# A change to a kernel

A Trainium2 kernel in Tile for eight cores. Each change is traced through the code before it is run; then its result is given, and at the end why.

## The inputs

From the reference program:

~~~python
kernel_name = 'mk_perceiver_d1_seqx_r2_2c8477'
~~~

The reference program's inputs, by name, type and shape, before any split over the cores:

~~~text
x: bfloat16 [1, 512, 512]
ctx_1024: bfloat16 [1, 8192, 512]
L0_xattn_w_sim: bfloat16 [1536]
L0_xattn_b_sim: bfloat16 [1]
L0_xattn_W_qv: bfloat16 [2048, 512]
L0_xattn_b_qv: bfloat16 [512]
L0_attn_Wq: bfloat16 [512, 1024]
L0_attn_bq: bfloat16 [1024]
L0_attn_Wk: bfloat16 [512, 256]
L0_attn_bk: bfloat16 [256]
L0_attn_Wv: bfloat16 [512, 256]
L0_attn_bv: bfloat16 [256]
L0_attn_Wo: bfloat16 [1024, 512]
L0_attn_bo: bfloat16 [512]
L0_ffn_gate_w: bfloat16 [512, 8]
L0_ffn_sh_gate: bfloat16 [512, 1024]
L0_ffn_sh_up: bfloat16 [512, 1024]
L0_ffn_sh_down: bfloat16 [1024, 512]
L0_ffn_rt_gate: bfloat16 [8, 512, 1024]
L0_ffn_rt_up: bfloat16 [8, 512, 1024]
L0_ffn_rt_down: bfloat16 [8, 1024, 512]
~~~

## The kernel

This version passes the check below. Parts that the changes do not touch are left out, as marked.

~~~python
import numpy as np
import concourse.bass as bass
from concourse import mybir
from contextlib import ExitStack
AX = ("core_a", "core_b", "hbm")
GROUPS = [list(range(8))]
BF = mybir.dt.bfloat16
F32 = mybir.dt.float32
I32 = mybir.dt.int32
ACTF = mybir.ActivationFunctionType
ALU = mybir.AluOpType
AXX = mybir.AxisListType.X
CAP = 128
WARM0 = 8
def input_shard_spec():
    return {
        "ctx_1024": (None, AX, None),
        "L0_ffn_rt_gate": (AX, None, None),
        "L0_ffn_rt_up": (AX, None, None),
        "L0_ffn_rt_down": (AX, None, None),
    }
def _consts():
    p = np.arange(128)
    ident = np.eye(128, dtype=np.float32)
    e16 = (p[:, None] % 16 == np.arange(16)[None, :]).astype(np.float32)
    ustrict = (p[:, None] < p[None, :]).astype(np.float32)
    iota = np.broadcast_to(p[None, :].astype(np.float32), (128, 128)).copy()
    expand = np.zeros((128, 128), np.float32)
    for q in range(16):
        expand[q, q::16] = 1.0
    rot = np.zeros((128, 128), np.float32)
    for m in range(128):
        if m % 64 < 32:
            rot[m + 32, m] = -1.0
        else:
            rot[m - 32, m] = 1.0
    d = 64
# ... lines 38 to 40 left out
    for s in range(8):
        pos = np.array([c * 128 + s * 16 + q for c in range(4) for q in range(16)], np.float32)
        ang = (pos[:, None] * inv[None, :]).astype(np.float32)
        cs = np.concatenate([np.cos(ang), np.cos(ang)], -1).T
        sn = np.concatenate([np.sin(ang), np.sin(ang)], -1).T
# ... lines 46 to 52 left out
def kernel(tc, ins, outs):
# ... lines 54 to 59 left out
    c_f32 = nc.inline_tensor(np.concatenate([ident_n, e16_n], axis=1).astype(np.float32), name="c_f32")
    eid_n = np.broadcast_to(np.arange(8, dtype=np.float32)[:, None, None], (8, 128, 1))
    c_rope = nc.inline_tensor(np.concatenate([rope_n.reshape(8, 128, 256), eid_n], axis=2).copy(), name="c_rope")
    c_mask = nc.inline_tensor(mask_n.astype(b16), name="c_mask")
    pid = nc.sync.partition_id()
# ... lines 65 to 68 left out
    V, A, G = nc.vector, nc.scalar, nc.gpsimd
    st = ExitStack()
    ET = mybir.EngineType
    with st, tc.manual_schedule(engines={ET.PE, ET.Activation, ET.DVE, ET.SP}):
# ... lines 73 to 79 left out
        def S(name):
            return ps_s.tile([128, 512], F32, name=name, tag="s")
        def T(name, dt=BF):
            return ps_t.tile([128, 1024 if dt == BF else 512], dt, name=name, tag="t")
        def O(name):
            return ps_o.tile([128, 512], F32, name=name, tag="o")
        dma = nc.sync.dma_start
        xt = [p1.tile([128, 512], BF, name=f"xt{c}") for c in range(4)]
        ct = [p1.tile([128, 2, 512], BF, name=f"ct{j}") for j in range(4)]
        cv = ctx.rearrange("(p j) d -> p j d", j=8)
        identt = sb.tile([128, 128], BF, name="identt")
        w12 = sb.tile([12, 128], BF, name="w12")
        dma(out=xt[0][:], in_=x[0:128, :])
        dma(out=xt[1][:], in_=x[128:256, :])
        dma(out=identt[:], in_=c_id[:, :])
        dma(out=w12[:], in_=wsim.rearrange("(k p) -> k p", p=128))
# ... lines 96 to 100 left out
        wqv = p1.tile([128, 17, 512], BF, name="wqv")
        wv_v = ins["L0_xattn_W_qv"][:, :].rearrange("(c p) n -> p c n", p=128)
        G.memset(wqv[:, 16, :], 0.0)
        xo = sb.tile([64, 512], BF, name="xo")
        w1b = p1.tile([128, 512], BF, name="w1b")
        cf = sb.tile([128, 144], F32, name="cf")
        cbf = sb.tile([128, 528], BF, name="cbf")
        dma(out=wqv[:, 4:8, :], in_=wv_v[:, 4:8, :])
        for c in range(4):
            dma(out=xo[16 * c : 16 * c + 16, :], in_=x[bass.ds(pid * 16 + c * 128, 16), :])
        dma(out=wqv[:, 8:12, :], in_=wv_v[:, 8:12, :])
        dma(out=w1b[:], in_=wsim[0:512].partition_broadcast(128))
        dma(out=cf[:], in_=c_f32[:, :])
        dma(out=cbf[:], in_=c_bf[:, :])
        dma(out=wqv[:, 0:4, :], in_=wv_v[:, 0:4, :])
        dma(out=wqv[0:1, 16, :], in_=ins["L0_xattn_b_qv"][None, :])
        dma(out=wqv[:, 12:16, :], in_=wv_v[:, 12:16, :])
        wkk = sb.tile([128, 5, 256], BF, name="wkk")
        wvv = sb.tile([128, 5, 256], BF, name="wvv")
        wq = sb.tile([128, 5, 1024], BF, name="wq")
        wkr = sb.tile([128, 5, 256], BF, name="wkr")
        wqp = sb.tile([128, 5, 1024], BF, name="wqp")
        for t_, nm, bn in ((wkk, "L0_attn_Wk", "L0_attn_bk"), (wvv, "L0_attn_Wv", "L0_attn_bv")):
            G.memset(t_[:, 4, :], 0.0)
            dma(out=t_[:, 0:4, :], in_=ins[nm][:, :].rearrange("(c p) n -> p c n", p=128))
            dma(out=t_[0:1, 4, :], in_=ins[bn][None, :])
        rope = sb.tile([128, 257], F32, name="rope")
        dma(out=rope[:], in_=c_rope[bass.ds(pid, 1), :, :].rearrange("a p f -> (a p) f"))
        ropv = rope[:, 0:256].rearrange("p (k s t) -> p k s t", k=2, s=2)
        eid = rope[:, 256:257]
        mrow = sb.tile([128, 128], BF, name="mrow")
        dma(out=mrow[:], in_=c_mask[bass.ds(pid, 1), :, :].rearrange("a p f -> (a p) f"))
        gwb = sb.tile([128, 4, 8], BF, name="gwb")
        dma(out=gwb[:], in_=ins["L0_ffn_gate_w"][:, :].rearrange("(c p) n -> p c n", p=128), allow_slow_non_contiguous=True)
        G.memset(wq[:, 4, :], 0.0)
        dma(out=wq[:, 0:4, :], in_=ins["L0_attn_Wq"][:, :].rearrange("(c p) n -> p c n", p=128))
        dma(out=wq[0:1, 4, :], in_=ins["L0_attn_bq"][None, :])
        wo = sb.tile([128, 9, 512], BF, name="wo")
        G.memset(wo[:, 8, :], 0.0)
        shg = sb.tile([128, 4, 1024], BF, name="shg")
        shu = sb.tile([128, 4, 1024], BF, name="shu")
        shd = sb.tile([128, 8, 512], BF, name="shd")
        rtg = sb.tile([128, 4, 1024], BF, name="rtg")
        rtu = sb.tile([128, 4, 1024], BF, name="rtu")
        rtd = sb.tile([128, 8, 512], BF, name="rtd")
        def load_o():
            wo_v = ins["L0_attn_Wo"][:, :].rearrange("(b h g d) n -> h d b g n", b=2, h=2, g=4)
            for hh in range(2):
                for b in range(2):
                    dma(out=wo[64 * hh : 64 * hh + 64, 4 * b : 4 * b + 4, :], in_=wo_v[hh, :, b])
            dma(out=wo[0:1, 8, :], in_=ins["L0_attn_bo"][None, :])
        def load_m(t_, src):
            v = src.rearrange("(c p) n -> p c n", p=128)
            st_ = t_.shape[1] // 4
            for j in range(0, t_.shape[1], st_):
                dma(out=t_[:, j : j + st_], in_=v[:, j : j + st_])
# ... lines 157 to 165 left out
        ones = sb.tile([128, 128], BF, name="ones")
        V.memset(ones[:], 1.0)
        wrm = sb.tile([128, 512], BF, name="wrm")
        V.memset(wrm[:], 0.0)
        def warm(n, pool=None):
            w_ = T("warmt", F32) if pool == "t" else S("warm")
            for _ in range(n):
                mm(w_[:, 0:512], lhsT=wrm[:, 0:128], rhs=wrm[:], start=True, stop=True)
        warm(WARM0)
        onesd = sb.tile([128, 128], BF, name="onesd")
        V.memset(onesd[:], 1.0 / 512.0)
        onesf = sb.tile([128, 128], F32, name="onesf")
        V.memset(onesf[:], 1.0)
        epst = sb.tile([128, 1], F32, name="epst")
        V.memset(epst[:], 1e-5)
        wf = sb.tile([128, 3, 4], F32, name="wf")
        w2f, w3f = wf[:, 1, :], wf[:, 2, :]
        gwf = sb.tile([128, 4, 8], F32, name="gwf")
        G.tensor_copy(gwf[:], gwb[:])
        e64 = sb.tile([128, 4, 64], BF, name="e64")
# ... lines 186 to 188 left out
        def rstd(out, var, P):
            A.activation(out, var, ACTF.Ln, bias=epst[0:P, :])
            A.activation(out, out, ACTF.Exp, scale=-0.5)
        def ln_stat(src, P, name):
            b6 = wk.tile([P, 6], F32, name=name + "_b6", tag="b6")
            mv = sb.tile([P, 2], F32, name=name + "_mv")
            rs = sb.tile([P, 1], F32, name=name + "_rs")
            V.bn_stats(b6[:], src)
            V.bn_aggr(mv[:], b6[:])
            return mv, rs
        def ln_rs(st_, P=128):
            rstd(st_[1][:], st_[0][:, 1:2], P)
        def ln_norm(dst, src, st_):
            V.tensor_scalar(dst, src, st_[0][:, 0:1], st_[1][:, 0:1], op0=ALU.subtract, op1=ALU.mult)
        hc = [p1.tile([128, 512], BF, name=f"hc{c}") for c in range(4)]
        gT = [p1.tile([128, 4, 256], BF, name=f"gT{h}") for h in range(2)]
        cT = [p1.tile([128, 4, 512], BF, name=f"cT{h}") for h in range(2)]
        def ctx_transpose(j2, pool, engs):
            dst = cT[j2 // 2][:, :, (j2 % 2) * 256 : (j2 % 2) * 256 + 256]
            for q_ in range(2):
                t = pool[0].tile([128, 1024], BF, name="ctp", tag=pool[1])
                for d_ in range(2):
                    for jj in range(2):
                        nc.tensor.transpose(t[:, (d_ * 2 + jj) * 128 : (d_ * 2 + jj + 1) * 128], ct[j2][:, jj, (2 * q_ + d_) * 128 : (2 * q_ + d_) * 128 + 128], ident)
                engs[q_](dst[:, 2 * q_ : 2 * q_ + 2], t[:, 0:512].rearrange("p (d k) -> p d k", d=2))
        def hc_transpose(h):
            for q_ in range(2):
                t = (ps_o if h else ps_s).tile([128, 1024], BF, name="htp", tag="o" if h else "s")
# ... lines 217 to 220 left out
                for d_ in range(2):
                    dc = 2 * q_ + d_
                    if q_ == 0:
                        V.tensor_scalar(gT[h][:, dc, :], t[:, d_ * 256 : d_ * 256 + 256], w3f[:, dc : dc + 1], w2f[:, dc : dc + 1], op0=ALU.mult, op1=ALU.add)
                    else:
                        A.activation(gT[h][:, dc, :], t[:, d_ * 256 : d_ * 256 + 256], ACTF.Identity, scale=w3f[:, dc : dc + 1], bias=w2f[:, dc : dc + 1])
        nmh = sb.tile([128, 4, 2], F32, name="nmh")
        negm = sb.tile([128, 4], F32, name="negm")
        lsum = sb.tile([128, 4], F32, name="lsum")
        lsh = sb.tile([128, 4, 2], F32, name="lsh")
        sts, pts, pTs = {}, {}, {}
        def smax(c, h):
            V.tensor_reduce(nmh[:, c, h : h + 1], sts[c, h][:], axis=AXX, op=ALU.max, negate=True)
        def smm(c, h, red=True):
            s = sts[c, h] = O("s") if c == 2 else S("s")
            for dc in range(4):
                mm(s[:], lhsT=gT[c // 2][:, dc, (c % 2) * 128 : (c % 2) * 128 + 128], rhs=cT[h][:, dc, :], start=(dc == 0), stop=(dc == 3))
            if red:
                smax(c, h)
        def sexp(c):
            V.tensor_tensor(negm[:, c : c + 1], nmh[:, c, 0:1], nmh[:, c, 1:2], op=ALU.min)
            pts[c] = [wk.tile([128, 512], BF, name=f"pt{h}", tag=f"pt{h}") for h in range(2)]
            for h in range(2):
                A.activation(pts[c][h][:], sts[c, h][:], ACTF.Exp, bias=negm[:, c : c + 1], accum_out=lsh[:, c, h : h + 1])
        def ptrans(c):
            pTs[c] = []
            for h, eng in ((0, V.tensor_copy), (1, A.copy)):
                tp = T("ptp")
                for j in range(4):
                    nc.tensor.transpose(tp[:, j * 128 : j * 128 + 128], pts[c][h][:, j * 128 : j * 128 + 128], ident)
                pT = wk.tile([128, 4, 128], BF, name=f"pT{h}", tag=f"pT{h}", bufs=3)
                eng(pT[:].rearrange("p a b -> p (a b)"), tp[:, 0:512])
                pTs[c].append(pT)
        def pv(c, sl=slice(0, 512), pool=None):
            o = (pool or O)("o")
            for j in range(8):
                mm(o[:, 0 : sl.stop - sl.start], lhsT=pTs[c][j // 4][:, j % 4, :], rhs=ct[j // 2][:, j % 2, sl], start=(j == 0), stop=(j == 7))
            return o
        a1 = sb.tile([128, 4], F32, name="a1")
        def a1_dot(c):
            junk = wk.tile([128, 512], BF, name="junk", tag="junk")
            V.scalar_tensor_tensor(junk[:], hc[c][:], 1.0, w1b[:], op0=ALU.mult, op1=ALU.mult, accum_out=a1[:, c : c + 1])
        wqb = sb.tile([128, 12], BF, name="wqb")
        wob = sb.tile([128, 9], BF, name="wob")
        wqs = sb.tile([128, 12], F32, name="wqs")
        wos = sb.tile([128, 9], F32, name="wos")
        def fold_rows(w, n, name, after=None):
            f = p1.tile([128, n, 128], F32, name=name)
            if after is not None:
                G.tensor_copy(f[:, 0, 0:1], after)
            for j in range(0, n, 4):
                e = min(j + 4, n)
                G.tensor_tensor(f[:, j:e], w[:, j:e, 0:128], w[:, j:e, 128:256], op=ALU.add)
                for d in (256, 384):
                    G.tensor_tensor(f[:, j:e], f[:, j:e], w[:, j:e, d : d + 128], op=ALU.add)
            for d in (64, 32):
                G.tensor_tensor(f[:, :, 0:d], f[:, :, 0:d], f[:, :, d : 2 * d], op=ALU.add)
            return f
        def row_sum(w, k, dst):
            junk = wk.tile([128, 512], BF, name="junka", tag="junka")
            A.activation(junk[:], w[:, k, :], ACTF.Copy, accum_out=dst)
        def wo_sum(k):
            row_sum(wo, k, wos[:, k : k + 1])
        def reorder_q(b, h, eng):
            eng(
                wqp[:, :, b * 512 : b * 512 + 512].rearrange("p k (g h d) -> p k h g d", g=4, h=2)[:, :, h],
                wq[:, :, b * 512 + h * 256 : b * 512 + h * 256 + 256].rearrange("p k (g d) -> p k g d", g=4),
            )
        fq = fold_rows(wqv[:, 4:12, :], 8, "fq")
        pt_, po_, VC, AC = (ps_t, "t"), (ps_o, "o"), V.tensor_copy, A.copy
        s0 = ln_stat(xt[0][:], 128, "lx0")
        ln_rs(s0)
# ... lines 293 to 328 left out
        msend = sb.tile([128, 4], F32, name="msend")
        V.tensor_scalar_mul(msend[:], negm[:], -1.0)
        mall = sb.tile([128, 8, 4], F32, name="mall")
        with tc.collective(replica_groups=GROUPS, shared_outs=[mall[:]], sems=1) as cc:
            inc = cc.remote_dma_broadcast_einops(mall[:], msend[:], remote_sem=cc.sems[0], repeat="R p f -> S p R f")
            cc.wait_inc(cc.sems[0], inc, acquire=[mall[:]])
        a1_dot(0)
        a1_dot(1)
        V.tensor_copy(wo[0:1, 0, 0:1], mall[0:1, 0, 0:1])
        mg = sb.tile([128, 4], F32, name="mg")
        V.tensor_reduce(mg[:], mall[:].rearrange("p r c -> p c r"), axis=AXX, op=ALU.max)
        wgt = sb.tile([128, 4], F32, name="wgt")
# ... lines 341 to 343 left out
        dma(out=shg[:, 0:2], in_=shg_v[:, 0:2])
# ... lines 345 to 347 left out
        osA = p1.tile([128, 3, 516], BF, name="osA")
        osB = p1.tile([128, 1, 516], BF, name="osB")
        V.tensor_tensor(lsum[:], lsh[:, :, 0], lsh[:, :, 1], op=ALU.add)
        lw = sb.tile([128, 4], F32, name="lw")
        V.tensor_tensor(lw[:], lsum[:], wgt[:], op=ALU.mult)
        V.tensor_scalar_mul(osA[:, 0, 0:512], o0[:], wgt[:, 0:1])
        for os_, sl in ((osA, slice(0, 3)), (osB, slice(3, 4))):
            G.memset(os_[:, :, 514:516], 0.0)
            G.tensor_copy(os_[:, :, 512], lw[:, sl])
            G.tensor_tensor(os_[:, :, 513], lw[:, sl], os_[:, :, 512], op=ALU.subtract)
        so = ln_stat(xo[:], 64, "lo")
        for k in (13, 14, 15):
# ... lines 360 to 364 left out
        M = sb.tile([128, 4], F32, name="M")
        V.tensor_tensor(M[:], mg[:], a1[:], op=ALU.add)
        mx1 = sb.tile([128, 1], F32, name="mx1")
        V.tensor_reduce(mx1[:], M[:], axis=AXX, op=ALU.max)
        ln_rs(so, 64)
        V.tensor_reduce(wqs[:, 0:8], fq[:, :, 0:32], axis=AXX, op=ALU.add)
        A.activation(osA[:, 1, 0:512], o1[:], ACTF.Copy, scale=wgt[:, 1:2])
        for k in range(3):
# ... lines 373 to 375 left out
        V.tensor_scalar_mul(wqb[:], wqs[:], 1.0 / 512.0)
        o3a = pv(3, slice(0, 256))
        tm = T("mxT", F32)
        nc.tensor.transpose(tm[0:1, 0:128], mx1[:], identf)
        o3b = pv(3, slice(256, 384))
        o3c = pv(3, slice(384, 512), S)
        mxp = sb.tile([128, 1], F32, name="mxp")
        G.memset(mxp[:], 0.0)
        V.tensor_reduce(mxp[0:1, :], tm[0:1, 0:128], axis=AXX, op=ALU.max)
        hco = sb.tile([64, 512], BF, name="hco")
# ... lines 386 to 389 left out
        fT = sb.tile([128, 17, 64], BF, name="fT")
# ... lines 391 to 397 left out
        nmx = sb.tile([128, 1], F32, name="nmx")
        V.tensor_scalar_mul(nmx[:], t[:, 0:1], -1.0)
        eb = sb.tile([128, 4], BF, name="eb")
# ... lines 401 to 403 left out
        def mean1(ks, stop=False):
            for k in ks:
                mm(mps[:, 0:64], lhsT=wqb[:, k - 4 : k - 3].to_broadcast([128, 128]), rhs=fT[:, k, :], start=False, stop=(stop and k == ks[-1]), skip_group_check=True)
        for n in range(4):
            mm(x1h[n // 2][:, (n % 2) * 64 : (n % 2) * 64 + 64], lhsT=xo[:, n * 128 : n * 128 + 128], rhs=ident[0:64, 0:64], start=(n % 2 == 0), stop=False, skip_group_check=True)
        def x1_part(ks, last=False, ns=range(4)):
            for k in ks:
                for n in ns:
                    mm(x1h[n // 2][:, (n % 2) * 64 : (n % 2) * 64 + 64], lhsT=wqv[:, k, n * 128 : n * 128 + 128], rhs=fT[:, k, :], start=False, stop=(last and k == ks[-1]), skip_group_check=True)
        x1_part([16, 0])
        orA = p1.tile([128, 3, 516], BF, name="orA")
        orB = p1.tile([128, 1, 516], BF, name="orB")
        with tc.collective(replica_groups=GROUPS, shared_outs=[orA[:], orB[:]], sems=2) as cc:
            SZ = {"S": 8, "R": 8, "q": 16}
            incA = cc.remote_dma_broadcast_einops(orA[:], osA[:], remote_sem=cc.sems[0], rearrange="R (S q) c f -> S (R q) c f", sizes=SZ)
            incB = cc.remote_dma_broadcast_einops(orB[:], osB[:], remote_sem=cc.sems[1], rearrange="R (S q) c f -> S (R q) c f", sizes=SZ)
            cc.wait_inc(cc.sems[0], incA, acquire=[orA[:]])
            cc.wait_inc(cc.sems[1], incB, acquire=[orB[:]])
        hqp = [T("hq", F32), S("hq3")]
        rl = sb.tile([128, 64], F32, name="rl")
        def hq_mm(cs):
            for c in cs:
                or_ = orB[:, 0] if c == 3 else orA[:, c]
                hq = hqp[c // 3]
                for u_ in range(2):
                    mm(hq[:, 256 + 16 * c : 272 + 16 * c], lhsT=or_[:, 512 + u_ : 513 + u_].to_broadcast([128, 128]), rhs=e16, start=(u_ == 0), stop=(u_ == 1))
                for dc in range(4):
                    mm(hq[:, dc * 64 + c * 16 : dc * 64 + c * 16 + 16], lhsT=or_[:, dc * 128 : dc * 128 + 128], rhs=e16, start=True, stop=True)
        def hq_norm(n_, h):
            sl = slice(48, 64) if h else slice(0, 48)
            w_ = sl.stop - sl.start
            hqv = hqp[h][:, 0:256].rearrange("p (d t) -> p d t", d=4)
            if n_ == 0:
                V.reciprocal(rl[:, sl], hqp[h][:, 256 + sl.start : 256 + sl.stop])
            elif n_ == 1:
                V.tensor_tensor(fT[:, 4:8, sl], hqv[:, :, sl], rl[:, sl].unsqueeze(1).to_broadcast([128, 4, w_]), op=ALU.mult)
            else:
                V.tensor_tensor(fT[:, 8:12, sl], fT[:, 4:8, sl], fT[:, 0:4, sl], op=ALU.mult)
        hq_mm((0, 1, 2))
        hq_norm(0, 0)
# ... lines 444 to 449 left out
        re = sb.tile([128, 1], F32, name="re")
        V.reciprocal(re[:], t[:, 4:5])
        hq_mm((3,))
        x1_part([1, 2, 3])
        reorder_q(0, 0, A.copy)
        A.copy(shg[0:1, 2, 0:1], orB[0:1, 0, 0:1])
        for j in (2, 3):
            dma(out=shg[:, j], in_=shg_v[:, j])
        load_m(shu, ins["L0_ffn_sh_up"][:, :])
        shd_v = ins["L0_ffn_sh_down"][:, :].rearrange("(c p) n -> p c n", p=128)
        dma(out=shd[:, 0:2], in_=shd_v[:, 0:2])
        x1b = sb.tile([128, 256], BF, name="x1b")
        for h in range(2):
            A.copy(x1b[:, 128 * h : 128 * h + 128], x1h[h][:, 0:128])
        reorder_q(0, 1, A.copy)
        hq_norm(1, 0)
        hcbar = sb.tile([128, 4], F32, name="hcbar")
# ... lines 467 to 474 left out
        reorder_q(1, 1, V.tensor_copy)
        V.tensor_reduce(wos[:, 3:4], wo[:, 3, :], axis=AXX, op=ALU.add)
        x1_part(range(4, 8))
        for dc in range(4):
# ... lines 479 to 482 left out
        mean_s = sb.tile([128, 64], F32, name="mean_s")
        A.copy(mean_s[:], mps[:, 0:64])
        for k in (7, 8):
            wo_sum(k)
        d1b = sb.tile([128, 4, 64], BF, name="d1b")
        d1 = sb.tile([128, 4, 64], F32, name="d1")
        sq1 = sb.tile([128, 4, 64], BF, name="sq1")
        hs = [slice(0, 2), slice(2, 4)]
        def cen1(dst, h):
            V.tensor_tensor(dst[:, hs[h]], x1h[h][:, 0:128].rearrange("p (c t) -> p c t", c=2), mean_s[:].unsqueeze(1).to_broadcast([128, 2, 64]), op=ALU.subtract)
        for h in range(2):
            x1_part(range(10, 16), True, (2 * h, 2 * h + 1))
# ... lines 495 to 500 left out
        x1s = sb.tile([128, 256], F32, name="x1s")
        x1T = sb.tile([128, 5, 64], BF, name="x1T")
        G.memset(x1T[:, 4, :], 1.0)
        stdb = sb.tile([128, 64], BF, name="stdb")
        rs1 = sb.tile([128, 64], F32, name="rs1")
        ln1 = sb.tile([128, 64], F32, name="ln1")
# ... lines 507 to 510 left out
        KO = [4, 0, 1, 2, 3]
# ... lines 512 to 514 left out
        def xin(kc):
            return d1b[:, kc, :] if kc < 4 else stdb[:]
        def k_mm(r, kcs):
            w_ = (wkk, wkr)[r]
            for b in range(2):
                for kc in kcs:
                    mm(kps[r][:, b * 64 : b * 64 + 64], lhsT=w_[:, kc, b * 128 : b * 128 + 128], rhs=xin(kc), start=(kc == 0 and b == 0), stop=(kc == 4), skip_group_check=True)
        def q_mm(b, kcs):
            for g in range(4):
                for kc in kcs:
                    mm(qps_[b][:, g * 64 : g * 64 + 64], lhsT=wqp[:, kc, (b * 4 + g) * 128 : (b * 4 + g) * 128 + 128], rhs=xin(kc), start=(kc == 0 and g == 0), stop=(kc == 4), skip_group_check=True)
# ... lines 526 to 539 left out
        rr = sb.tile([128, 2, 2, 64], F32, name="rr")
        def rope_rs(k):
            V.tensor_tensor(rr[:, k], ropv[:, k], rs1[:].unsqueeze(1).to_broadcast([128, 2, 64]), op=ALU.mult)
        rope_rs(0)
        G.tensor_tensor(x1T[:, 0:4, :], d1[:], rs1[:].unsqueeze(1).to_broadcast([128, 4, 64]), op=ALU.mult)
        for h in range(2):
            A.copy(x1s[:, 128 * h : 128 * h + 128], x1h[h][:, 0:128])
        for k in range(4, 7):
            wo_sum(k)
        ksend = sb.tile([128, 2, 64], BF, name="ksend")
        vsend = sb.tile([64, 256], BF, name="vsend")
        k1_ = sb.tile([128, 2, 64], F32, name="k1_")
        k2_ = sb.tile([128, 2, 64], F32, name="k2_")
# ... lines 553 to 555 left out
        rope_rs(1)
        V.tensor_tensor(ksend[:], k1_[:], k2_[:], op=ALU.add)
        qb = sb.tile([128, 2, 4, 2, 4, 16], BF, name="qb")
        G.memset(qb[:], 0.0)
        qs = sb.tile([128, 2, 256], BF, name="qs")
        qc = sb.tile([128, 2, 256], BF, name="qc")
        vps = O("vps")
        def v_mm(ns):
            for n_ in ns:
                mm(vps[0:64, 0:256], lhsT=x1T[:, KO[n_], :], rhs=wvv[:, KO[n_], :], start=(n_ == 0), stop=(n_ == 4))
        for b in range(2):
            for dst, r in ((qc, 0), (qs, 1)):
                V.tensor_tensor(dst[:, b].rearrange("p (g t) -> p g t", g=4), qps_[b][:, 0:256].rearrange("p (g t) -> p g t", g=4), rr[:, 1, r, :].unsqueeze(1).to_broadcast([128, 4, 64]), op=ALU.mult)
            v_mm((3, 4) if b else (0, 1, 2))
            mm(qrp_[b][:, 0:256], lhsT=ident, rhs=qc[:, b, :], start=True, stop=False)
            mm(qrp_[b][:, 0:256], lhsT=rotm, rhs=qs[:, b, :], start=False, stop=True)
            for hh in range(2):
                sl = slice(64 * hh, 64 * hh + 64)
                A.copy(qb[sl, b, :, hh], qrp_[b][sl, 0:256].rearrange("p (g c q) -> p c g q", g=4, c=4))
        kall = sb.tile([128, 8, 128], BF, name="kall")
        vall = sb.tile([128, 4, 256], BF, name="vall")
        with tc.collective(replica_groups=GROUPS, shared_outs=[kall[:]], sems=1) as cc:
            inc = cc.remote_dma_broadcast_einops(kall[:], ksend[:].rearrange("p b t -> p (b t)"), remote_sem=cc.sems[0], repeat="R p f -> S p R f")
            cc.wait_inc(cc.sems[0], inc, acquire=[kall[:]])
        kview = kall[:].rearrange("p r (b c q) -> p b c r q", b=2, c=4)
        sat, pat, PTt = {}, {}, {}
        def at_a(c):
            n = (c + 1) * 128
            for b in range(2):
                s = sat[c, b] = S("sa")
                mm(s[:, c * 128 : n], lhsT=expd, rhs=mrow[:], start=True, stop=False, skip_group_check=True)
                mm(s[:, 0:n], lhsT=qb[:, b, c].rearrange("p h g q -> p (h g q)"), rhs=kview[:, b, 0 : c + 1], start=False, stop=True, skip_group_check=True)
        at_a(3)
        V.tensor_copy(vsend[:], vps[0:64, 0:256])
        V.tensor_copy(shd[0:1, 2, 0:1], vsend[0:1, 0:1])
        with tc.collective(replica_groups=GROUPS, shared_outs=[vall[:]], sems=1) as cc:
            inc = cc.remote_dma_broadcast_einops(vall[:], vsend[:], remote_sem=cc.sems[0], repeat="R (c q) f -> S (R q) c f", sizes={"R": 8, "q": 16, "c": 4})
            cc.wait_inc(cc.sems[0], inc, acquire=[vall[:]])
        for j in (2, 4, 6):
            dma(out=shd[:, j : j + 2], in_=shd_v[:, j : j + 2])
        load_m(rtg, ins["L0_ffn_rt_gate"][0])
        load_m(rtu, ins["L0_ffn_rt_up"][0])
        ot = sb.tile([128, 2, 4, 64], BF, name="ot")
# ... lines 599 to 601 left out
        la0 = [sb.tile([128, 2], F32, name=f"la0_{c}") for c in range(2)]
        nms = {}
        def at_m(c):
            n = (c + 1) * 128
            for b in range(2):
                nm = nms[c, b] = wk.tile([128, 1], F32, name="nm", tag="nm", bufs=8)
                V.tensor_reduce(nm[:], sat[c, b][:, 0:n], axis=AXX, op=ALU.max, negate=True)
        def at_b(c):
            n = (c + 1) * 128
            pat[c] = [wk.tile([128, 512], BF, name=f"p_{b}", tag=f"p_{b}", bufs=3) for b in range(2)]
            for b in range(2):
                acc = {"accum_out": la0[c][:, b : b + 1]} if c < 2 else {}
                A.activation(pat[c][b][:, 0:n], sat[c, b][:, 0:n], ACTF.Exp, bias=nms[c, b][:], **acc)
        def at_n(c):
            n = (c + 1) * 128
            for b in range(2):
                V.tensor_scalar_mul(pat[c][b][:, 0:n], pat[c][b][:, 0:n], la0[c][:, b : b + 1])
        def at_c(c):
            n = (c + 1) * 128
            PTt[c] = []
            for b in range(2):
                tp = T("ptt")
                PT = wk.tile([128, 4, 128], BF, name=f"PT{b}", tag=f"PT{b}", bufs=3)
                for k in range(c + 1):
                    nc.tensor.transpose(tp[:, k * 128 : k * 128 + 128], pat[c][b][:, k * 128 : k * 128 + 128], ident)
                src = tp[:, 0:n].rearrange("p (k q) -> p k q", q=128)
                if b == 0 or c in (0, 2):
                    V.tensor_copy(PT[:, 0 : c + 1, :], src)
                else:
                    A.copy(PT[:, 0 : c + 1, :], src)
                PTt[c].append(PT)
        def at_d(c, av, la, c0, w_):
            for b in range(2):
                for hh in range(2):
                    sl = slice(64 * hh, 64 * hh + 64)
                    for dst, is_l in ((la, True), (av, False)) if la is not None else ((av, False),):
                        dv = dst[sl, 0 : 8 * w_].rearrange("p (b g c q) -> p b c g q", b=2, g=4, q=16)[:, b, c - c0]
                        for k in range(c + 1):
                            rhs = PTt[c][b][:, k, hh * 64 : hh * 64 + 64].rearrange("p (g q) -> p g q", g=4)
                            lhsT = ones[:, 0:64] if is_l else vall[:, k, (2 * b + hh) * 64 : (2 * b + hh) * 64 + 64]
                            mm(dv, lhsT=lhsT, rhs=rhs, start=(k == 0), stop=(k == c), skip_group_check=True)
        rla = sb.tile([128, 256], F32, name="rla")
# ... lines 644 to 665 left out
        at_n(0)
        at_d(1, av1, None, 1, 16)
        A.activation(rla[:], lap[:, 0:256], ACTF.Ln)
        A.activation(rla[:], rla[:], ACTF.Exp, scale=-1.0)
        at_c(0)
        warm(1)
        at_d(0, av0, None, 0, 16)
        V.tensor_tensor(ott[:, :, 32:64], avp[:, 0:256].rearrange("p (bg t) -> p bg t", t=32), rla[:].rearrange("p (bg t) -> p bg t", t=32), op=ALU.mult)
        for c, av in ((1, av1), (0, av0)):
            A.copy(ott[:, :, 16 * c : 16 * c + 16], av[:, 0:128].rearrange("p (bg t) -> p bg t", t=16))
        G.tensor_scalar_mul(wob[:], wos[:], 1.0 / 512.0)
        x2p = [S("x2p0"), S("x2p1")]
        mps2 = O("mps2")
        first = True
        for k in range(9):
            rhs = ot[:, (k - 1) // 4, (k - 1) % 4, :] if k else ones[:, 0:64]
            mm(mps2[:, 0:64], lhsT=wob[:, (k + 8) % 9 : (k + 8) % 9 + 1].to_broadcast([128, 128]), rhs=rhs, start=(k == 0), stop=(k == 8))
        g1 = sb.tile([128, 4, 64], F32, name="g1")
        V.tensor_tensor(g1[:], d1[:], mps2[:, 0:64].unsqueeze(1).to_broadcast([128, 4, 64]), op=ALU.subtract)
        for h_ in range(2):
            for k in range(9):
                rhs = ot[:, (k - 1) // 4, (k - 1) % 4, :] if k else ones[:, 0:64]
                for n in range(2):
                    mm(x2p[h_][:, n * 64 : n * 64 + 64], lhsT=wo[:, (k + 8) % 9, (2 * h_ + n) * 128 : (2 * h_ + n) * 128 + 128], rhs=rhs, start=(k == 0 and n == 0), stop=(k == 8), skip_group_check=True)
        d2b = sb.tile([128, 4, 64], BF, name="d2b")
        d2 = sb.tile([128, 4, 64], F32, name="d2")
        sq2 = sb.tile([128, 4, 64], BF, name="sq2")
        x2v = [x2p[h_][:, 0:128].rearrange("p (c t) -> p c t", c=2) for h_ in range(2)]
        for h_ in range(2):
            V.tensor_tensor(d2b[:, hs[h_]], x2v[h_], g1[:, hs[h_]], op=ALU.add)
            V.tensor_tensor(d2[:, hs[h_]], x2v[h_], g1[:, hs[h_]], op=ALU.add)
            V.tensor_tensor(sq2[:, hs[h_]], d2b[:, hs[h_]], d2b[:, hs[h_]], op=ALU.mult)
        es1.close()
        p3 = st.enter_context(tc.sbuf_pool(name="p3", bufs=1, reuse_waits="tile"))
        xrow = [p3.tile([64, 256], BF, name=f"xrow{h_}") for h_ in range(2)]
        lg = S("lg")
        def lg_mm(dcs):
            for dc in dcs:
                mm(lg[0:64, 0:8], lhsT=d2[:, dc, :], rhs=gwf[:, dc, :], start=(dc == 0), stop=(dc == 3))
        for h_ in range(2):
            t = T("xnr")
            for dc in range(2):
                nc.tensor.transpose(t[0:64, dc * 128 : dc * 128 + 128], d2b[:, 2 * h_ + dc, :], ident)
            A.copy(xrow[h_][:], t[0:64, 0:256])
            if h_ == 0:
                lg_mm((0, 1))
# ... lines 712 to 714 left out
        def shared_in(ps_, w_, i0, i1):
            for i in range(i0, i1):
                for dc in range(4):
                    mm(ps_[:, i * 64 : i * 64 + 64], lhsT=w_[:, dc, i * 128 : i * 128 + 128], rhs=d2b[:, dc, :], start=(dc == 0), stop=(dc == 3))
        lnk = p3.tile([64, 1], F32, name="lnk")
        rsk = p3.tile([64, 1], F32, name="rsk")
        stdk = p3.tile([64, 1], F32, name="stdk")
        rs2 = p3.tile([128, 64], F32, name="rs2")
# ... lines 723 to 732 left out
        x2b = p3.tile([128, 256], BF, name="x2b")
        x2s = p3.tile([128, 256], F32, name="x2s")
        x2lo = p3.tile([128, 256], BF, name="x2lo")
        for h_ in range(2):
            V.tensor_tensor(x2s[:, 128 * h_ : 128 * h_ + 128], x2p[h_][:, 0:128], x1s[:, 128 * h_ : 128 * h_ + 128], op=ALU.add)
        lgs = p3.tile([64, 8], F32, name="lgs")
        V.tensor_copy(lgs[:], lg[0:64, 0:8])
        mx8 = p3.tile([64, 8], F32, name="mx8")
        V.max(mx8[:], lgs[:])
        ix8 = p3.tile([64, 8], mybir.dt.uint32, name="ix8")
        route = p3.tile([64, 4], BF, name="route")
        G.memset(route[:], 0.0)
        z = p3.tile([64, 3], F32, name="z")
        V.tensor_scalar_mul(z[:, 0:1], mx8[:, 0:1], -1.0)
        V.tensor_copy(x2b[:], x2s[:])
        A.activation(z[:, 1:2], z[:, 0:1], ACTF.Exp, scale=rsk[:, 0:1])
        A.activation(rs2[:], st2[:, 0:64], ACTF.Ln, bias=epst[:])
        A.activation(rs2[:], rs2[:], ACTF.Exp, scale=-0.5)
        A.preload_act_table_set("silu_and_others")
        V.max_index(ix8[:], mx8[:], lgs[:])
        V.tensor_copy(route[:, 0:1], ix8[:, 0:1])
        V.tensor_scalar(z[:, 2:3], z[:, 1:2], 1.0, stdk[:, 0:1], op0=ALU.add, op1=ALU.mult)
        with nc.allow_low_precision(reason="scores travel in bf16"):
            V.reciprocal(route[:, 1:2], z[:, 2:3])
        t1 = p3.tile([128, 512], F32, name="t1")
        sth = p3.tile([128, 512], F32, name="sth")
        rs2v = rs2[:].unsqueeze(1).to_broadcast([128, 8, 64])
        V.tensor_tensor(t1[:].rearrange("p (i t) -> p i t", i=8), sg[:].rearrange("p (i t) -> p i t", i=8), rs2v, op=ALU.mult)
        A.activation(sth[:], t1[:], ACTF.Silu)
        xall = [p3.tile([128, 4, 256], BF, name=f"xall{h_}") for h_ in range(2)]
        rall = p3.tile([128, 4, 4], BF, name="rall")
        with tc.collective(replica_groups=GROUPS, shared_outs=[xall[0][:], xall[1][:], rall[:]], sems=3) as cc:
            SZ3 = {"R": 8, "q": 16, "c": 4}
            incs = [cc.remote_dma_broadcast_einops(d_[:], s_[:], remote_sem=cc.sems[n], repeat="R (c q) f -> S (R q) c f", sizes=SZ3) for n, (d_, s_) in enumerate(((xall[0], xrow[0]), (xall[1], xrow[1]), (rall, route)))]
            G.tensor_tensor(x2lo[:], x2s[:], x2b[:], op=ALU.subtract)
            for n, d_ in enumerate((xall[0], xall[1], rall)):
                cc.wait_inc(cc.sems[n], incs[n], acquire=[d_[:]])
        def shared_down(a, b):
            for ih in range(a, b):
                i, h = ih // 2, ih % 2
                mm(fb[0:64, h * 256 : h * 256 + 256], lhsT=sact[:, i, :], rhs=shd[:, i, h * 256 : h * 256 + 256], start=False, stop=False, skip_group_check=True)
        sthr = p3.tile([128, 512], F32, name="sthr")
        for h_ in range(2):
            G.tensor_tensor(sthr[:, 256 * h_ : 256 * h_ + 256].rearrange("p (i t) -> p i t", i=4), sth[:, 256 * h_ : 256 * h_ + 256].rearrange("p (i t) -> p i t", i=4), rs2v[:, 0:4], op=ALU.mult)
        A.copy(rtd[0:1, 0, 0:1], rall[0:1, 0, 0:1])
        rtd_v = ins["L0_ffn_rt_down"][0].rearrange("(c p) n -> p c n", p=128)
        for h_ in range(2):
            dma(out=rtd[:, 4 * h_ : 4 * h_ + 4], in_=rtd_v[:, 4 * h_ : 4 * h_ + 4])
        msk = p3.tile([128, 4], BF, name="msk")
        V.tensor_scalar(msk[:], rall[:, :, 0], eid, None, op0=ALU.is_equal)
        scr = p3.tile([128, 4], F32, name="scr")
        V.tensor_tensor(scr[:], rall[:, :, 1], msk[:], op=ALU.mult)
        big = p3.tile([128, 4], F32, name="big")
        V.tensor_scalar(big[:], rall[:, :, 0], eid, 4096.0, op0=ALU.not_equal, op1=ALU.mult)
        sact = p3.tile([128, 8, 64], BF, name="sact")
        def sact_half(h):
            V.tensor_tensor(sact[:, 4 * h : 4 * h + 4].rearrange("p a b -> p (a b)"), sthr[:, 256 * h : 256 * h + 256], su[:, 256 * h : 256 * h + 256], op=ALU.mult)
        fb = S("fb")
        def xr_mm():
            for dc in range(4):
                for x_ in (x2b, x2lo):
                    mm(fb[0:64, dc * 128 : dc * 128 + 128], lhsT=x_[:, dc * 64 : dc * 64 + 64], rhs=ident, start=(dc == 0 and x_ is x2b), stop=False, skip_group_check=True)
        tpos = t = S("pos")
        mm(t[:, 0:4], lhsT=ustr, rhs=msk[:], start=True, stop=False, skip_group_check=True)
        mm(t[:, 1:4], lhsT=ones[:], rhs=msk[:, 0:3], start=False, stop=False, skip_group_check=True)
        mm(t[:, 2:4], lhsT=ones[:], rhs=msk[:, 0:2], start=False, stop=False, skip_group_check=True)
        mm(t[:, 3:4], lhsT=ones[:], rhs=msk[:, 0:1], start=False, stop=True, skip_group_check=True)
        xr_mm()
        cnti = p3.tile([1, 1], I32, name="cnti")
        oh8 = p3.tile([128, 4, 8], BF, name="oh8")
        V.tensor_tensor(oh8[:], iota[:, 0:8].unsqueeze(1).to_broadcast([128, 4, 8]), rall[:, :, 0:1].to_broadcast([128, 4, 8]), op=ALU.is_equal)
        tcnt = S("cnt")
        pos = p3.tile([128, 4], F32, name="pos")
        def dispatch(k, pool, mid, before_xs, after_xs):
            sel = pool.tile([128, 4, CAP], BF, name=f"sel{k}", tag=f"sel{min(k, 1)}")
            if k:
                pk = pool.tile([128, 4], F32, name=f"pk{k}", tag=f"pk{min(k, 1)}")
                V.tensor_scalar_add(pk[:], pos[:], -float(CAP) * k)
            else:
                pk = pos
            sels = pool.tile([128, 4, CAP], BF, name=f"sels{k}", tag=f"sels{min(k, 1)}")
            for c in range(4):
                V.tensor_scalar(sels[:, c, :], iota[:, 0:CAP], pk[:, c : c + 1] if k else tpos[:, c : c + 1], scr[:, c : c + 1], op0=ALU.is_equal, op1=ALU.mult)
            if k == 0:
                V.tensor_tensor(pos[:], tpos[:, 0:4], big[:], op=ALU.add)
            before_xs()
            xs = [T("xs", F32), T("xs", F32)]
            for n_, c in enumerate((0, 1, 2, 3)):
                for dc in range(4):
                    mm(xs[dc // 2][:, (dc % 2) * CAP : (dc % 2) * CAP + CAP], lhsT=xall[dc // 2][:, c, (dc % 2) * 128 : (dc % 2) * 128 + 128], rhs=sels[:, c, :], start=(n_ == 0 and dc % 2 == 0), stop=(n_ == 3), skip_group_check=True)
            xsT = [pool.tile([128, 2, CAP], BF, name=f"xsT{k}_{h}", tag=f"xsT{min(k, 1)}_{h}") for h in range(2)]
            V.tensor_copy(xsT[0][:].rearrange("p a b -> p (a b)"), xs[0][:, 0 : 2 * CAP])
            A.copy(xsT[1][:].rearrange("p a b -> p (a b)"), xs[1][:, 0 : 2 * CAP])
            after_xs()
            actT = [pool.tile([128, 2, CAP], BF, name=f"actT{k}_{i}", tag=f"actT{min(k, 1)}_{i}") for i in range(4)]
            yp = [O("yp"), T("yp", F32)]
            def down(i2):
                for i in range(2):
                    I = i2 * 2 + i
                    for h in range(2):
                        mm(yp[h][0:CAP, 0:256], lhsT=actT[i2][:, i, :], rhs=rtd[:, I, h * 256 : h * 256 + 256], start=(I == 0), stop=(I == 7))
            for i2 in range(4):
                g, u = S("g"), S("u")
                for t_, w_ in ((g, rtg), (u, rtu)):
                    for i in range(2):
                        for dc in range(4):
                            I = i2 * 2 + i
                            mm(t_[:, i * CAP : i * CAP + CAP], lhsT=w_[:, dc, I * 128 : I * 128 + 128], rhs=xsT[dc // 2][:, dc % 2, :], start=(dc == 0), stop=(dc == 3))
                gv, uv = g[:, 0 : 2 * CAP], u[:, 0 : 2 * CAP]
                th = pool.tile([128, 2 * CAP], F32, name=f"th{k}_{i2}", tag=f"th{min(k, 1)}_{i2}")
                A.activation(th[:], gv, ACTF.Silu)
                V.tensor_tensor(actT[i2][:].rearrange("p a b -> p (a b)"), th[:], uv, op=ALU.mult)
                if i2 == 1:
                    for c in range(4):
                        V.tensor_scalar(sel[:, c, :], iota[:, 0:CAP], pk[:, c : c + 1], None, op0=ALU.is_equal)
                if i2:
                    down(i2 - 1)
            stp = T("stp")
            for c in range(4):
                nc.tensor.transpose(stp[0:CAP, c * 128 : c * 128 + 128], sel[:, c, :], ident)
            selT = pool.tile([128, 4, 128], BF, name=f"selT{k}", tag=f"selT{min(k, 1)}")
            A.copy(selT[0:CAP].rearrange("p a b -> p (a b)"), stp[0:CAP, 0:512])
            mid()
            down(3)
            y = pool.tile([128, 512], BF, name=f"y{k}", tag=f"y{min(k, 1)}")
            V.tensor_copy(y[0:CAP, 0:256], yp[0][0:CAP, 0:256])
            A.copy(y[0:CAP, 256:512], yp[1][0:CAP, 0:256])
            return selT, y
        def before_xs():
            sact_half(0)
        def after_xs():
            for c in range(4):
                mm(tcnt[0:1, 0:8], lhsT=ones[:, 0:1], rhs=oh8[:, c, :], start=(c == 0), stop=(c == 3))
            shared_down(0, 3)
            sact_half(1)
            V.tensor_reduce(cnti[:], tcnt[0:1, 0:8], axis=AXX, op=ALU.max)
        def nop():
            pass
        selT, y = dispatch(0, p3, nop, before_xs, after_xs)
        shared_down(3, 7)
        psd = [p3.tile([128, 512], BF, name=f"psd{c}") for c in range(4)]
        def unpermute(selT_, y_, add):
            for c in range(4):
                for h, eng in ((0, V.tensor_copy), (1, A.copy)):
                    sl = slice(256 * h, 256 * h + 256)
                    pp = T("pp", F32) if h else S("pp")
                    mm(pp[:, 0:256], lhsT=selT_[0:CAP, c, :], rhs=y_[0:CAP, sl], start=True, stop=True)
                    dst = psd[c][:, sl]
                    if add:
                        V.tensor_tensor(dst, dst, pp[:, 0:256], op=ALU.add)
                    else:
                        eng(dst, pp[:, 0:256])
        unpermute(selT, y, False)
        prv = [p3.tile([128, 512], BF, name=f"prv{c}") for c in range(4)]
        def exchange_partials():
            with tc.collective(replica_groups=GROUPS, shared_outs=[p_[:] for p_ in prv], sems=4) as cc:
                SZ = {"S": 8, "R": 8, "q": 16}
                incs = [cc.remote_dma_broadcast_einops(prv[c][:], psd[c][:], remote_sem=cc.sems[c], rearrange="R (S q) f -> S (R q) f", sizes=SZ) for c in range(4)]
                for c in range(4):
                    cc.wait_inc(cc.sems[c], incs[c], acquire=[prv[c][:]])
        exchange_partials()
        shared_down(7, 16)
        fsend = [[p3.tile([64, 256], BF, name=f"fsend{h}_{g}") for g in range(2)] for h in range(2)]
        fin = [[p3.tile([128, 2, 256], BF, name=f"fin{h}_{g}") for g in range(2)] for h in range(2)]
        base = p3.tile([64, 512], F32, name="base")
        def finish(again):
            rows = (slice(0, 32), slice(32, 64))
            def e64_mm(dst, c, h, first, last):
                mm(dst[0:64, h * 256 : h * 256 + 256], lhsT=e64[:, c, :], rhs=prv[c][:, h * 256 : h * 256 + 256], start=first, stop=last, skip_group_check=True)
            if not again:
                for c in range(2):
                    for h in range(2):
                        e64_mm(fb, c, h, False, c == 1)
                fp1 = O("fp1")
                for h in range(2):
                    for c in (2, 3):
                        e64_mm(fp1, c, h, c == 2 and h == 0, c == 3)
                cols = [slice(256 * h, 256 * h + 256) for h in range(2)]
                fbs = p3.tile([64, 512], F32, name="fbs")
                for h in range(2):
                    V.tensor_copy(fbs[rows[1], cols[h]], fb[rows[1], cols[h]])
                    A.copy(fsend[h][0][rows[0], :], fb[rows[0], cols[h]])
                for h in range(2):
                    V.tensor_tensor(fsend[h][1][rows[1], :], fp1[rows[1], cols[h]], fbs[rows[1], cols[h]], op=ALU.add)
                A.copy(base[rows[0], :], fb[rows[0], :])
                V.tensor_tensor(base[rows[1], :], fp1[rows[1], :], fbs[rows[1], :], op=ALU.add)
            else:
                fp = O("fp")
                for c in range(4):
                    for h in range(2):
                        e64_mm(fp, c, h, c == 0 and h == 0, c == 3)
                for g in range(2):
                    for h in range(2):
                        sl = slice(256 * h, 256 * h + 256)
                        V.tensor_tensor(fsend[h][g][rows[g], :], fp[rows[g], sl], base[rows[g], sl], op=ALU.add)
            PC = [(h, g) for g in range(2) for h in range(2)]
            with tc.collective(replica_groups=GROUPS, shared_outs=[fin[h][g][:] for h, g in PC], sems=4) as cc:
                incs = [cc.remote_dma_broadcast_einops(fin[h][g][:], fsend[h][g][rows[g], :], remote_sem=cc.sems[n], repeat="R (c q) f -> S (R q) c f", sizes={"R": 8, "q": 16, "c": 2}) for n, (h, g) in enumerate(PC)]
                for n, (h, g) in enumerate(PC):
                    cc.wait_inc(cc.sems[n], incs[n], acquire=[fin[h][g][:]])
            for h, g in PC:
                dma(out=outs[0][0][256 * g : 256 * g + 256, 256 * h : 256 * h + 256].rearrange("(c p) d -> p c d", p=128), in_=fin[h][g][:])
        finish(False)
        peak = nc.values_load(cnti[0:1, 0:1], min_val=0, max_val=512)
        with tc.If(peak > CAP):
            unpermute(*dispatch(1, p3, nop, nop, nop), False)
            with tc.If(peak > 2 * CAP):
                for k in range(2, (512 + CAP - 1) // CAP):
                    unpermute(*dispatch(k, p3, nop, nop, nop), True)
            exchange_partials()
            finish(True)
~~~

## The check

Each version is built for the chip and then run in the instruction-level simulator with its race detector on. The run must end, and the outputs must be finite and agree with the reference within bounds. A version can fail by a data race, a semaphore race, a deadlock, NaN or inf, wrong values, a read of memory that it has not written, or a refusal by the build. The simulator fills memory that was never written with NaN and refuses most reads of bytes that still belong to an earlier tile. Tile gives a tile its slot at its first write; tiles of one tag take their slots in the order in which the code first writes them, while other ready work may be reordered; a deadlock over slots is found when the kernel is built. The race detector takes semaphore waits and drains, with what follows from them, as order. Queue order serves between TensorE's matmuls and transposes, except in the row-tile case below; on another engine it does not order a compute instruction's write after an earlier compute instruction's read, whatever the distance. It also counts as data races, when nothing orders them, two engines on one PSUM bank and 32-partition quadrant, reads included; two matmuls from different row tiles of one tiling mode into one bank and quadrant; and two Pool instructions in which different Q7 cores both read or both write the same 16 partitions, the cores being counted from each operand's start partition. A wait on an engine's compute instruction covers its earlier compute instructions. Most reads of SBUF or PSUM bytes last written under another tensor's name are refused, padding included.

## Change 1, to the kernel above

~~~diff
--- before.py
+++ after.py
@@ -892,8 +892,10 @@
                     cc.wait_inc(cc.sems[c], incs[c], acquire=[prv[c][:]])
         exchange_partials()
         shared_down(7, 16)
-        fsend = [[p3.tile([64, 256], BF, name=f"fsend{h}_{g}") for g in range(2)] for h in range(2)]
-        fin = [[p3.tile([128, 2, 256], BF, name=f"fin{h}_{g}") for g in range(2)] for h in range(2)]
+        fsa = p3.tile([64, 512], BF, name="fsa")
+        fina = p3.tile([128, 2, 512], BF, name="fina")
+        fsend = [[None, p3.tile([64, 256], BF, name=f"fsend{h}")] for h in range(2)]
+        fin = [[None, p3.tile([128, 2, 256], BF, name=f"fin{h}")] for h in range(2)]
         base = p3.tile([64, 512], F32, name="base")
         def finish(again):
             rows = (slice(0, 32), slice(32, 64))
@@ -909,12 +911,11 @@
                         e64_mm(fp1, c, h, c == 2 and h == 0, c == 3)
                 cols = [slice(256 * h, 256 * h + 256) for h in range(2)]
                 fbs = p3.tile([64, 512], F32, name="fbs")
-                for h in range(2):
-                    V.tensor_copy(fbs[rows[1], cols[h]], fb[rows[1], cols[h]])
-                    A.copy(fsend[h][0][rows[0], :], fb[rows[0], cols[h]])
+                A.copy(fsa[rows[0], :], fb[rows[0], :])
+                V.tensor_copy(fbs[:], fb[0:64, :])
                 for h in range(2):
                     V.tensor_tensor(fsend[h][1][rows[1], :], fp1[rows[1], cols[h]], fbs[rows[1], cols[h]], op=ALU.add)
-                A.copy(base[rows[0], :], fb[rows[0], :])
+                A.copy(base[rows[0], :], fbs[rows[0], :])
                 V.tensor_tensor(base[rows[1], :], fp1[rows[1], :], fbs[rows[1], :], op=ALU.add)
             else:
                 fp = O("fp")
@@ -924,14 +925,14 @@
                 for g in range(2):
                     for h in range(2):
                         sl = slice(256 * h, 256 * h + 256)
-                        V.tensor_tensor(fsend[h][g][rows[g], :], fp[rows[g], sl], base[rows[g], sl], op=ALU.add)
-            PC = [(h, g) for g in range(2) for h in range(2)]
-            with tc.collective(replica_groups=GROUPS, shared_outs=[fin[h][g][:] for h, g in PC], sems=4) as cc:
-                incs = [cc.remote_dma_broadcast_einops(fin[h][g][:], fsend[h][g][rows[g], :], remote_sem=cc.sems[n], repeat="R (c q) f -> S (R q) c f", sizes={"R": 8, "q": 16, "c": 2}) for n, (h, g) in enumerate(PC)]
-                for n, (h, g) in enumerate(PC):
-                    cc.wait_inc(cc.sems[n], incs[n], acquire=[fin[h][g][:]])
-            for h, g in PC:
-                dma(out=outs[0][0][256 * g : 256 * g + 256, 256 * h : 256 * h + 256].rearrange("(c p) d -> p c d", p=128), in_=fin[h][g][:])
+                        V.tensor_tensor(fsend[h][1][rows[1], :] if g else fsa[rows[0], sl], fp[rows[g], sl], base[rows[g], sl], op=ALU.add)
+            PC = [(0, fina, fsa[rows[0], :], slice(0, 512))] + [(1, fin[h][1], fsend[h][1][rows[1], :], slice(256 * h, 256 * h + 256)) for h in range(2)]
+            with tc.collective(replica_groups=GROUPS, shared_outs=[dst[:] for _, dst, _, _ in PC], sems=len(PC)) as cc:
+                incs = [cc.remote_dma_broadcast_einops(dst[:], src, remote_sem=cc.sems[n], repeat="R (c q) f -> S (R q) c f", sizes={"R": 8, "q": 16, "c": 2}) for n, (g, dst, src, sl) in enumerate(PC)]
+                for n, (g, dst, src, sl) in enumerate(PC):
+                    cc.wait_inc(cc.sems[n], incs[n], acquire=[dst[:]])
+            for g, dst, src, sl in PC:
+                dma(out=outs[0][0][256 * g : 256 * g + 256, sl].rearrange("(c p) d -> p c d", p=128), in_=dst[:])
         finish(False)
         peak = nc.values_load(cnti[0:1, 0:1], min_val=0, max_val=512)
         with tc.If(peak > CAP):
~~~

### Trace

1. Hunks in order.
 - Allocation: four `fsend` tiles [64,256] and four `fin` tiles [128,2,256] become `fsa` [64,512], `fina` [128,2,512], plus `fsend[h][1]` and `fin[h][1]` for h = 0, 1, all BF in `p3`.
 - First-pass drain of `fb`: ScalarE copies `fb[rows[0], :]`, 512 wide, into `fsa`. VectorE copies `fb[0:64, :]` into all of `fbs`. `base[rows[0]]` is now taken from `fbs` (SBUF) instead of `fb` (PSUM).
 - Second pass: the g = 0 result goes to `fsa[rows[0], sl]`, the g = 1 result to `fsend[h][1][rows[1], :]`.
 - `PC` becomes three tuples; the collective goes from 4 semaphores to 3 and the output DMAs from 4 to 3.

2. Space. Before, per partition: `fsend` 4 × 512 B = 2048 and `fin` 4 × 1024 B = 4096, giving 6144. After: `fsa` 1024, `fina` 2048, two `fsend` 1024, two `fin` 2048, again 6144. `fbs` keeps its [64,512] F32 shape. No growth arises.

3. Indexing through `None`. Does any line still touch `fsend[h][0]` or `fin[h][0]`? The first pass uses `fsend[h][1]`. The second uses `fsend[h][1][rows[1], :] if g else fsa[rows[0], sl]`, so for g = 0 the conditional takes `fsa`, for g = 1 it takes index 1. `PC` uses `fin[h][1]` and `fsend[h][1]`. The `None` entries are never subscripted.

4. The new pair of reads of one bank. `fb` is a [128,512] F32 tile, 2048 B, exactly one PSUM bank. `A.copy(fsa[rows[0], :], fb[rows[0], :])` reads quadrant 0, and `V.tensor_copy(fbs[:], fb[0:64, :])` reads quadrants 0 and 1. Formerly VectorE read only quadrant 1. Can the two reads meet in quadrant 0? The Trainium skill, in "PSUM — Partial Sum Buffer", says that a ScalarE read with a VectorE read on one bank and quadrant is a collision, so order is needed. Both accesses name the same tensor `fb` and come from ordinary Tile instructions outside any `tile_critical`. Tile's bank overlap tracker serialises any same-bank pair of two engines within a tensor, reads included, and emits the semaphore. So VectorE's copy follows ScalarE's copy through a wait. `manual_schedule` fixes instruction order and leaves the generated waits in place; the kernel has no hand-written ones here. The same tracker must order printed lines elsewhere: `cen1` on VectorE reads `x1h[h][:, 0:128]`, and `A.copy(x1s...)` reads the same columns with no data passing from one to the other. The pair is ordered.

5. Could that order close a cycle? ScalarE queue: `fsa` copy, then the `base[rows[0]]` copy. VectorE queue: `fbs` copy, two `tensor_tensor` into `fsend`, `base[rows[1]]`. The `fbs` copy waits on the `fsa` copy; the `base[rows[0]]` copy waits on the `fbs` copy. All edges run forward in program order, so nothing waits on itself. The ScalarE copy stands behind only the last matmul on `fb`.

6. Who finished `fb`? `shared_down(7, 16)` adds i = 3 to 7, and `e64_mm(fb, c, h, False, c == 1)` adds c = 0, 1 with both halves, writing rows 0–63 and columns 0–511. `xr_mm` opened the accumulation over all four 128-column blocks. So the new wide reads touch only written elements, and the read-after-write edge to TensorE covers both engines.

7. Initialisation of the new reads. `base[rows[0]]` reads `fbs[0:32, :]`; these rows are new, written by `V.tensor_copy(fbs[:], ...)` under the name `fbs` before the copy. Is `fsa[32:64]` ever read? The send's source is `fsa[rows[0], :]`, only 0–31. The lower 32 rows of `fsend[h][1]` are likewise unwritten and unsent. `fina` is wholly filled: each of 8 senders R supplies 16 q partitions for c = 0, 1, so 128 × 2 × 512.

8. Operand legality. `V.tensor_tensor(fsend[h][1][rows[1], :], fp1[...], fbs[...])` has one PSUM and one SBUF input, all starting at partition 32. `A.copy(base[rows[0], :], fbs[rows[0], :])` is SBUF to SBUF from partition 0. The Trainium skill's VectorE hang rule in "VectorE: DVE Perf Modes" concerns two SBUF inputs in different quadrants; no changed instruction has two SBUF inputs. PSUM is only read here, so the 4-byte write rule is not involved.

9. Values. `base[rows[0]]` was an F32 copy of `fb`; it now passes through F32 `fbs`, unchanged. Rows 0–31 send `fb` alone (tokens c = 0, 1), rows 32–63 send `fp1 + fbs` (c = 2, 3). `fsa` rounds once to BF, as `fsend[h][0]` did.

10. Collective. `PC` = (0, `fina`, `fsa[0:32]`, 0:512), (1, `fin[0][1]`, ..., 0:256), (1, `fin[1][1]`, ..., 256:512). `sems=len(PC)` is 3, n runs 0, 1, 2, one send and one wait per semaphore. Could one semaphore meet two increments? Each `incs[n]` is waited on its own `cc.sems[n]` with `acquire=[dst[:]]`. For n = 0, "R (c q) f -> S (R q) c f": 32 source rows split as c = 2, q = 16, f = 512, matching `fina`. For n = 1 and 2, f = 256 matches `fin[h][1]`.

11. Output. For g = 0, `outs[0][0][0:256, 0:512]` rearranged to [128,2,512] equals `fina`'s shape. For g = 1, rows 256:512 with each half of the columns. The three together cover 512 × 512 once; row 256g + 128c + 16R + q agrees with partition 16R + q, slot c.

12. Second trip under `tc.If(peak > CAP)`. VectorE rewrites `fsa` in two column halves after the first send read it; Tile tracks that write after read on `fsa`. `fina` is received again after the first output DMA read it; `fina` is declared in `shared_outs`, which is how the collective learns of the local readers. `fp` and `base` inputs keep equal start partitions for each g.

13. Weighing. Shapes, names, byte totals and semaphore counts agree. The riskiest new access is `V.tensor_copy(fbs[:], fb[0:64, :])` beside the ScalarE read of quadrant 0 of the same bank; it is closed by both being accesses to the single tensor `fb`, which Tile orders by bank. The forecast is that the version passes, the residual doubt being that one read pair.

Verdict before the run: it passes the check (chance of passing: 90 in 100).

### Result

The version passed the check.

## Why change 1 passed

A near version deadlocked:

~~~text
concourse.bass_interp.DeadlockException: Deadlock detected!
Tile fin0_1602 (needed by I-1621, InstRemoteDMABroadcastHostgenTriggerAnt from kernel.py::930) is waiting for a slot of tag 'fin0' (without tag= or offset=, a tile's tag is its name) of pool 'p3' (bufs=1); all of that tag's slots are held by fin0_1599.
Tile fsend0_1600 (needed by I-1617, InstTensorTensor from kernel.py::917) is waiting for a slot of tag 'fsend0' (without tag= or offset=, a tile's tag is its name) of pool 'p3' (bufs=1); all of that tag's slots are held by fsend0_1598.
If the tiles on a line above must be live at the same time, raise bufs= for their tag or give some of them another tag.
[cut]
~~~

From that version to this one:

~~~diff
--- before.py
+++ after.py
@@ -893,6 +893,6 @@
         exchange_partials()
         shared_down(7, 16)
-        fsend0 = p3.tile([64, 512], BF, name="fsend0")
-        fin0 = p3.tile([128, 2, 512], BF, name="fin0")
+        fsa = p3.tile([64, 512], BF, name="fsa")
+        fina = p3.tile([128, 2, 512], BF, name="fina")
         fsend = [[None, p3.tile([64, 256], BF, name=f"fsend{h}")] for h in range(2)]
         fin = [[None, p3.tile([128, 2, 256], BF, name=f"fin{h}")] for h in range(2)]
@@ -912,5 +912,5 @@
                 cols = [slice(256 * h, 256 * h + 256) for h in range(2)]
                 fbs = p3.tile([64, 512], F32, name="fbs")
-                A.copy(fsend0[rows[0], :], fb[rows[0], :])
+                A.copy(fsa[rows[0], :], fb[rows[0], :])
                 V.tensor_copy(fbs[:], fb[0:64, :])
                 for h in range(2):
@@ -926,6 +926,6 @@
                     for h in range(2):
                         sl = slice(256 * h, 256 * h + 256)
-                        V.tensor_tensor(fsend[h][1][rows[1], :] if g else fsend0[rows[0], sl], fp[rows[g], sl], base[rows[g], sl], op=ALU.add)
-            PC = [(0, fin0, fsend0[rows[0], :], slice(0, 512))] + [(1, fin[h][1], fsend[h][1][rows[1], :], slice(256 * h, 256 * h + 256)) for h in range(2)]
+                        V.tensor_tensor(fsend[h][1][rows[1], :] if g else fsa[rows[0], sl], fp[rows[g], sl], base[rows[g], sl], op=ALU.add)
+            PC = [(0, fina, fsa[rows[0], :], slice(0, 512))] + [(1, fin[h][1], fsend[h][1][rows[1], :], slice(256 * h, 256 * h + 256)) for h in range(2)]
             with tc.collective(replica_groups=GROUPS, shared_outs=[dst[:] for _, dst, _, _ in PC], sems=len(PC)) as cc:
                 incs = [cc.remote_dma_broadcast_einops(dst[:], src, remote_sem=cc.sems[n], repeat="R (c q) f -> S (R q) c f", sizes={"R": 8, "q": 16, "c": 2}) for n, (g, dst, src, sl) in enumerate(PC)]
~~~

The place that could most easily have broken is the pool tag. In `p3`, opened with `bufs=1`, a tile without `tag=` takes its name as its tag, as the near version's message states. There `fsend0` was both the wide [64,512] tile and, through `name=f"fsend{h}"` at h = 0, the [64,256] tile; `fin0` was doubled in the same way. Each pair shared one slot, and both tiles of each pair had to be live together.

The message follows those lines. `fsend0_1600`, needed by a TensorTensor, waits while `fsend0_1598` holds the slot; line 917 is the write to `fsend[h][1]`, so 1600 is the narrow tile and 1598 the wide one, which agrees with the allocation order. The wide tile cannot be released before its last accessor, which includes the second pass's write and send, and those stand after the narrow tile's first write. `fin0_1602` waits on `fin0_1599` in the same way.

Here `name="fsa"` and `name="fina"` differ from `fsend0`, `fsend1`, `fin0`, `fin1`, so six tags give six slots. The deciding rule comes from the message and from Tile's tag and `bufs` rule. The new shared-bank read of `fb` stays ordered as two accesses to one tensor.

On a chip. No chip run of this version is shown, and a pass in the simulator leaves that open.

The trace in hindsight. The forecast was right, but the trace never tested tile names against tags, the risk the near version shows; steps 2 and 3 checked only bytes and `None` indexing. Step 4 closed the `fb` bank pair soundly. Step 8's "no changed instruction has two SBUF inputs" holds in the second pass too: there `fsa[rows[0], sl]` is the output of a `tensor_tensor` whose inputs are `fp` (PSUM) and `base` (SBUF). Step 2's 6144 bytes on both sides recounts correctly. The pass settles, for the checker, the doubt over the `fb` reads.

To carry over. When tiles are merged or renamed in a pool with `bufs=1`, expand every f-string name and check that no two tiles live together get the same default tag.
